# A change to a kernel

A Trainium2 kernel in raw Bass. Each change is traced through the code before it is run; then its result is given, and at the end why.

## The inputs

From the reference program:

~~~python
kernel_name = 'mk_cond_resid_d2_seqx_r8_9a8d7d'
~~~

The reference program's inputs, by name, type and shape:

~~~text
x: float32 [128, 32, 256]
itok_Bx257_0_4111: int32 [128, 257]
itok_B_37_3939: int32 [128]
itok_B_0_7: int32 [128]
fside_8xS_0: float32 [8, 32]
L0_cond_Wq: float32 [256, 256]
L0_cond_Wk: float32 [128, 256]
L0_cond_Wv: float32 [128, 256]
L0_cond_Wo: float32 [256, 256]
L0_cond_q_norm_scale: float32 [32]
L0_cond_k_norm_scale: float32 [32]
L0_cond_k_blocks: float32 [4112, 4, 16, 32]
L0_cond_v_blocks: float32 [4112, 4, 16, 32]
L1_cond_weights: float32 [8, 32, 32]
~~~

## The kernel

This version passes the check below. Parts that the changes do not touch are left out, as marked.

~~~python
from contextlib import ExitStack
import concourse.bass as bass
from concourse import mybir
ALU = mybir.AluOpType
ACT = mybir.ActivationFunctionType
AX = mybir.AxisListType.X
F32 = mybir.dt.float32
BF16 = mybir.dt.bfloat16
I32 = mybir.dt.int32
I16 = mybir.dt.int16
P = 128
B, T, D = 128, 32, 256
G, M, HD = 4, 2, 32
HALF = HD // 2
GH = G * HD
BLOCK = 16
NBLK = 257
CBLK = 16 * NBLK
WINDOW = 128
TILES = B * T // P
SEEN_AT = 7
K_SCATTERS, Q_SCATTERS = 14, 5
BT = P // T
ROW = 2 * GH
PAIR = 2
NR = 80
WIN = PAIR * NR
NSUB = 8
NW = 3
JW = WINDOW // BLOCK + 3
RB = BLOCK // PAIR
RING = 8
LAG = 1
GT = 4
NGRP = TILES // GT
SCALE = float(D) ** -0.5
EPS = 1e-6
BIG = 2.0 ** 100
MISS = 131072.0
MAGIC = 12582912.0
INV2PI = 0.15915494309189535
TWO_PI = (6.28125, 0.00193500518798828125, 3.019915981956753e-07)
HALF_PI = 1.5707963267948966
PI_IN = 3.1415925
CONST_COLS = [("iota", NBLK), ("upos", WIN), ("inv", HALF), ("jwin", JW), ("tcol", 1), ("batch", 1), ("oprow", RB), ("eps", 1),
              ("ident", P), ("dmask", T), ("blk1", P), ("bdm", BT), ("earlier", 5 * P)]
CO = {}
NCONST = 0
# ... lines 49 to 51 left out
def attention_kernel(nc, xT, x, table, p0, p0T, subj, wkvT, wqT, woT, qs, ks, cache, wsub, consts, sel4, out):
    blk_dram = nc.dram_tensor("block_scratch", [B, JW], F32, kind="Internal").ap()
    ws_dram = nc.dram_tensor("subject_scratch", [B, HD * (HD + 1)], F32, kind="Internal").ap()
    merged = nc.dram_tensor("merged_blocks", [B * NW * BLOCK, ROW], F32, kind="Internal").ap()
    mask_dram = nc.dram_tensor("mask_scratch", [TILES, T, BT, WIN], BF16, kind="Internal").ap()
    with ExitStack() as ctx:
        def sb(name, shape, dt=F32):
            return ctx.enter_context(nc.sbuf_tensor(name, shape, dt))
        def sem(name):
            return ctx.enter_context(nc.semaphore(name))
        bank = [ctx.enter_context(nc.psum_tensor(f"bank{i}", [P, 512], F32)) for i in range(8)]
        cst = sb("cst", [P, NCONST])
        sel4_sb = sb("sel4_sb", [BT, P])
        wkv = sb("wkv", [P, 2, 2 * GH])
        wq = sb("wq", [P, 2, 2 * GH])
# ... lines 67 to 95 left out
        gidx = sb("gidx", [NR, 2, B], I32)
        gcur = [sb(f"gcur{i}", [NR, 2, BT], I32) for i in range(2)]
        dabs = sb("dabs", [P, NW, BLOCK])
        sel16 = sb("sel16", [P, BLOCK])
        dst_bt = sb("dst_bt", [P, T])
        sidx = sb("sidx", [P, TILES], I32)
        subj_i = sb("subj_i", [P, 1], I32)
        small_i = sb("small_i", [BT, 2, TILES], I32)
        small = sb("small", [BT, 2, TILES])
        pos = sb("pos", [P, TILES])
        par = sb("par", [P, TILES])
# ... lines 107 to 114 left out
        ccss = {w: (sb(f"cc_{w}", [P, TILES, HD]), sb(f"ss_{w}", [P, TILES, HD])) for w in "kq"}
        mask = [sb(f"mask{i}", [P, BT, WIN], BF16) for i in range(2)]
        wsg = sb("wsg", [P, TILES, HD + 1])
        sq = sb("sq", [P, 2, GT * 2 * GH])
# ... lines 119 to 128 left out
        blk_st = [nrm_rb[:, :, :, :].rearrange("p a k n -> p (a k n)"),
                  kv_all[:, :, :, :, :].rearrange("p r a b c -> p (r a b c)")]
        qbd = [sb(f"qbd{i}", [P, BT, M, P]) for i in range(2)]
        tflat = trig[:, :, :, :].rearrange("p a t d -> p (a t d)")
        kT, sm, pr = ([tflat[:, (2 * a + i) * 2 * WIN:(2 * a + i + 1) * 2 * WIN].rearrange("p (m w) -> p m w", m=2)
                       for i in range(2)] for a in range(3))
        nmax = [sb(f"nmax{i}", [P, M]) for i in range(2)]
        pT = [sb(f"pT{i}", [P, PAIR, M, P]) for i in range(2)]
        rsum = [sb(f"rsum{i}", [P, BT * M]) for i in range(2)]
        rinv = sb("rinv", [P, BT * M])
        rdiag = rb[:, 0, 0:256].rearrange("p (a t) -> p a t", t=T)
        oT = rb[:, 0, 256:512].rearrange("p (m b t) -> p m b t", m=M, b=BT)
        rbc = rb[:, 0, 512:768].rearrange("p (a t) -> p a t", t=T)
        xin = [a[:, 0:D] for a in (tab, junk)]
        x1 = [nrm[:, i, 0:D] for i in range(2)]
        ob = [nrm[:, i, D:2 * D] for i in range(2)]
        wbd = [sb(f"wbd{i}", [P, BT, HD]) for i in range(2)]
        def c(name):
            return cst[:, CO[name][0]:CO[name][1]]
        ident = c("ident")
        cst_in = sem("cst_in")
# ... lines 150 to 198 left out
        old_in = [sem(f"old_in{i}") for i in range(RING)]
        win_in = [sem(f"win_in{i}") for i in range(RING)]
        gcur_done = sem("gcur_done")
        pool_passed = sem("pool_passed")
        dve_passed = sem("dve_passed")
        kt_ps = sem("kt_ps")
        kt_done = sem("kt_done")
        s_done = sem("s_done")
        sm_done = sem("sm_done")
        exp_done = sem("exp_done")
        pt_ps = sem("pt_ps")
        pt_done = sem("pt_done")
        pv_done = sem("pv_done")
        rinv_done = sem("rinv_done")
# ... lines 213 to 226 left out
        proj_bank = [(bank[a], bank[a + 1]) for a in (0, 2, 6)]
        def alone(eng, sem_):
            eng.sem_inc(sem_, 1)
        def sizes(cnt):
            heads = G if cnt < NGRP else 2 * G
            return cnt % 2, "k" if cnt < NGRP else "q", heads, GT * heads * HD, cnt % NGRP
        def rope_a(eng, cnt):
            k, w, heads, n, grp = sizes(cnt)
            eng.wait_ge(nrm_done, cnt + 1)
            if cnt >= 2:
                eng.wait_ge(rope_done, cnt - 1)
            a = nrm[:, k, 0:n].rearrange("p (t h d) -> p t h d", t=GT, h=heads)
            cc = ccss[w][0][:, grp * GT:(grp + 1) * GT, :].rearrange("p t (o d) -> p t o d", o=1)\
                .broadcast_to([P, GT, heads, HD])
            eng.tensor_tensor(ra[:, k, 0:n].rearrange("p (t h d) -> p t h d", t=GT, h=heads), a, cc, ALU.mult)\
                .then_inc(ra_done, 1)
        def runs(emit):
            def driver(eng):
                emit(0, True, False)
                with eng.Fori(1, B // 8 - 1) as it:
                    emit(it, False, False)
                emit(B // 8 - 1, False, True)
            return driver
        @block.sync
        def _(sp):
# ... lines 252 to 255 left out
            def load_xt(grp):
                sp.dma_start(qT[:, grp * GT:(grp + 1) * GT, :, :], xT[:, grp * GT:(grp + 1) * GT, :, :]).then_inc(xt_in[grp], 16)
# ... lines 258 to 268 left out
            sp.wait_ge(ws_stored, 16)
            for q in range(BT):
                sp.dma_start(wsg[q * HD:(q + 1) * HD, :, :],
                             ws_dram.rearrange("(i q) (c e) -> q c i e", q=BT, c=HD)[q]).then_inc(ws_in, 16)
            sp.wait_ge(blk_out[0], 16)
            for grp in range(6, NGRP):
                load_xt(grp)
            sp.wait_ge(mask_out, 16 * BT)
            def load_mask(tile, k):
                for g in range(G):
                    sp.dma_start(mask[k][g * T:(g + 1) * T, :, :].rearrange("t q w -> t (q w)"),
                                 mask_dram[bass.ds(tile, 1), :, :, :].rearrange("i t q w -> (i t) (q w)"))\
                        .then_inc(mask_in[k], 16)
            def load_x(tile, k):
                sp.dma_start(xin[k][:, :], x[bass.ts(tile, P), :]).then_inc(x_in[k], 16)
            def step(it, first, last_):
                for k in range(2):
                    tile = it * 2 + k
                    if not last_:
                        sp.wait_ge(sm_done, tile * 4 + 4)
                        load_mask(tile + 2, k)
                        sp.wait_ge(x1_done, tile + 1)
                        load_x(tile + 2, k)
                    sp.wait_ge(ob_done, tile + 1)
                    sp.dma_start(out[bass.ts(tile, P), :], ob[k][:, :]).then_inc(o_out[k], 16)
# ... lines 294 to 300 left out
        def _(pool):
# ... lines 302 to 309 left out
            def fetch_blocks(i, w):
                pool.indirect_dma_start(blk_st[i], None, cache.rearrange("(r a) c -> r (a c)", a=BLOCK),
                                        bass.IndirectOffsetOnAxis(ap=blk_i[:, w:w + 1], axis=0),
                                        bounds_check=CBLK - 1, oob_is_err=False).then_inc(blk_in[i], 16)
            def store_blocks(i, w):
                pool.wait_ge(blk_in[i], 16)
                pool.dma_start(merged.rearrange("(b w o) c -> b w (o c)", w=NW, o=BLOCK)[:, w, :], blk_st[i])\
                    .then_inc(blk_out[w], 16)
# ... lines 318 to 322 left out
            def tables(w, sc_):
                cc, ss = ccss[w]
                lo_b, hi_b = (sc_[:, h * HALF:(h + 1) * HALF].rearrange("p (o d) -> p o d", o=1)
                              .broadcast_to([P, TILES, HALF]) for h in range(2))
                pool.tensor_tensor(cc[:, :, 0:HALF], cs[:, :, :], lo_b, ALU.mult)
                pool.tensor_tensor(cc[:, :, HALF:HD], cs[:, :, :], hi_b, ALU.mult)
                pool.tensor_tensor(ss[:, :, 0:HALF], minus_sn[:, :, :], hi_b, ALU.mult)
                pool.tensor_tensor(ss[:, :, HALF:HD], sn[:, :, :], lo_b, ALU.mult).then_inc(rope_rdy, 1)
# ... lines 331 to 336 left out
            def scatter(i):
                if i % GT == 0:
                    pool.wait_ge(rope_done, i // GT + 1)
                    pool.wait_ge(vcopy, 2 * (i // GT) + 2)
                pool.indirect_dma_start(merged, bass.IndirectOffsetOnAxis(ap=sidx[:, i:i + 1], axis=0), kvn[:, i, :], None,
                                        bounds_check=B * NW * BLOCK - 1, oob_is_err=False).then_inc(scat, 16)
# ... lines 343 to 353 left out
            def gather_old(index, k):
                pool.indirect_dma_start(kv[k][0:NR, :, :, :].rearrange("p a b c -> p (a b c)"), None,
                                        cache.rearrange("(r a) c -> r (a c)", a=PAIR),
                                        bass.IndirectOffsetOnAxis(ap=index, axis=0),
                                        bounds_check=CBLK * RB - 1, oob_is_err=False).then_inc(old_in[k], 16)
            def gather_new(index, k):
                pool.indirect_dma_start(kv[k][0:NR, :, :, :].rearrange("p a b c -> p (a b c)"), None,
                                        merged.rearrange("(r a) c -> r (a c)", a=PAIR),
                                        bass.IndirectOffsetOnAxis(ap=index, axis=0),
                                        bounds_check=B * NW * RB - 1, oob_is_err=False).then_inc(win_in[k], 16)
            pool.wait_ge(gidx_rdy, 1)
            pool.wait_ge(zeroed, 8)
# ... lines 366 to 368 left out
            for n in range(RING - LAG):
                pool.wait_ge(old_in[n], 16)
                gather_new(gidx[:, 1, n:n + 1], n)
                if n + 4 < RING:
                    gather_old(gidx[:, 0, n + 4:n + 5], n + 4)
            def step(it, first, last_):
                for k in range(2):
                    tile = it * 2 + k
                    if not last_:
                        pool.wait_ge(gcur_done, tile + 1)
                    for j in range(4):
                        if not last_:
                            pool.wait_ge(pv_done, tile * 4 + (j + 1))
                            alone(pool, pool_passed)
                            gather_old(gcur[k][:, 0, j:j + 1], 4 * k + j)
                        if last_ and (k == 1 or j >= LAG):
                            continue
                        kn, jn = (k, j - LAG) if j >= LAG else (1 - k, j + 4 - LAG)
                        pool.wait_ge(old_in[4 * kn + jn], 16 * (it + (1 if kn > k else 2)))
                        alone(pool, pool_passed)
                        gather_new(gidx[:, 1, 4 + jn:5 + jn] if first and kn > k else gcur[kn][:, 1, jn:jn + 1], 4 * kn + jn)
            runs(step)(pool)
        @block.scalar
        def _(act):
# ... lines 393 to 400 left out
            NLOW = WINDOW // PAIR
            def masks(tiles):
                for i in tiles:
                    nc.scalar.activation(mrow[:, i, :, 0:NLOW], u2[:, :, 0:NLOW], ACT.Relu, bias=lo[:, i:i + 1], scale=-BIG)
                    nc.scalar.activation(mrow[:, i, :, NLOW:NR], u2[:, :, NLOW:NR], ACT.Relu, bias=hi[:, i:i + 1], scale=BIG)\
                        .then_inc(mrow_rdy, 1)
            def store_masks():
                act.wait_ge(mrow_rdy, TILES)
                for q in range(BT):
                    act.dma_start(mask_dram[:, :, q, :].rearrange("i t w -> t i w"),
                                  mrow[q * T:(q + 1) * T, :, :, :].rearrange("p i e n -> p i (e n)")).then_inc(mask_out, 16)
# ... lines 412 to 419 left out
            def root(grp_cnt, k, n):
                act.wait_ge(ss_done, grp_cnt + 1)
                nc.scalar.activation(rms[:, k, 0:n], ssum[:, k, 0:n], ACT.Sqrt, bias=c("eps"), scale=1.0 / HD)\
                    .then_inc(rms_done, 1)
            def squares(cnt):
                k = cnt % 2
                for h in range(2):
# ... lines 427 to 433 left out
                    if cnt < NGRP:
                        nc.scalar.activation(sq[:, k, h * 2 * GH:(h + 1) * 2 * GH].rearrange("p (t n) -> p t n", t=2),
                                             src[:, :, 0:GH], ACT.Square).then_inc(sq_done, 1)
                        nc.scalar.activation(kvn[:, slice(cnt * GT + 2 * h, cnt * GT + 2 * h + 2), GH:ROW], src[:, :, GH:2 * GH], ACT.Copy)\
                            .then_inc(vcopy, 1)
                    else:
                        nc.scalar.activation(sq[:, k, h * 4 * GH:(h + 1) * 4 * GH], ps[:, :], ACT.Square)\
                            .then_inc(sq_done, 1)
            def evac(grp):
                for h in range(2):
                    act.wait_ge(qt_ps, 2 * grp + h + 1)
                    nc.scalar.activation(qT[:, slice(grp * GT + 2 * h, grp * GT + 2 * h + 2), :, :].rearrange("p t m q -> p (t m q)"),
                                         bank[4 + h][:, :], ACT.Copy).then_inc(qt_done, 1)
            def clear_kv(i):
                act.wait_ge(blk_out[1], 16)
                act.wait_ge(blk_out[2], 16)
                zero = c("iota")[64:P, 0:1].broadcast_to([P - 64, RING // 4 * PAIR * ROW])
                nc.scalar.activation(kv_all[64:P, i * RING // 4:(i + 1) * RING // 4, :, :, :].rearrange("p r a b c -> p (r a b c)"),
                                     zero, ACT.Copy).then_inc(zeroed, 1)
# ... lines 453 to 455 left out
            for cnt in range(2 * NGRP):
# ... lines 457 to 462 left out
                if 8 <= cnt < 12:
                    clear_kv(cnt - 8)
                root(cnt, cnt % 2, GT * G if cnt < NGRP else GT * 2 * G)
                if cnt >= NGRP + 3:
                    evac(cnt - NGRP - 3)
            for grp in range(NGRP - 3, NGRP):
                evac(grp)
            def kt_evac(m, k):
                act.wait_ge(kt_ps, m + 1)
                nc.scalar.activation(kT[k][:, :, :].rearrange("p b (e n) -> p (b e) n", e=PAIR),
                                     bank[4][:, :].rearrange("p (b n) -> p b n", b=4)[:, :, 0:NR],
                                     ACT.Copy).then_inc(kt_done, 1)
            def make_qbd(tile, k, g):
                nc.scalar.activation(qbd[k][g * HD:(g + 1) * HD, :, :, g * T:(g + 1) * T],
                                     qT[g * HD:(g + 1) * HD, bass.ds(tile, 1), :, :].rearrange(
                                         "p o m (q t) -> p (o q) m t", q=BT), ACT.Copy, scale=-1.0).then_inc(qbd_done, 1)
            act.wait_ge(zeroed, 8)
            act.wait_ge(qt_done, NB1)
            for g in range(G):
                make_qbd(0, 0, g)
            kt_evac(0, 0)
            def step(it, first, last_):
                for j in range(8):
                    n = it * 8 + j
                    b2 = j % 2
                    act.wait_ge(sm_done, n + 1)
                    if not (first and j < 2):
                        act.wait_ge(pt_ps, n - 1)
                    if j % 4 == 0 and not first:
                        act.wait_ge(rinv_done, it * 2 + (j // 4 - 1))
                    for m in range(M):
                        col = (j % 4) * M + m
                        ins = nc.scalar.activation(pr[b2][:, m, :], sm[b2][:, m, :], ACT.Exp,
                                                   bias=nmax[b2][:, m:m + 1], scale=-1.0,
                                                   accum_out=rsum[j // 4][:, col:col + 1])
                    ins.then_inc(exp_done, 1)
                    if j % 2 == 0 and not (last_ and j == 6):
                        if not (first and j == 0):
                            act.wait_ge(s_done, n)
                        kt_evac(it * 4 + (j // 2 + 1), (j // 2 + 1) % 2)
                    if not (last_ and j >= 4):
                        if j % 4 == 0 and not (first and j == 0):
                            act.wait_ge(s_done, n)
                        for g in ((0,), (1, 2), (3,), ())[j % 4]:
                            make_qbd(it * 2 + (j // 4 + 1), (j // 4 + 1) % 2, g)
            runs(step)(act)
        @block.vector
        def _(dve):
            n_chain = [0]
            def link(ins):
                n_chain[0] += 1
                ins.then_inc(chain, 1)
                dve.wait_ge(chain, n_chain[0])
            V = nc.vector
# ... lines 517 to 549 left out
            def reduced(dest, shift):
                link(V.tensor_scalar(kk[:, :, :], ang[:, :, :], INV2PI, shift / (2 * 3.141592653589793), ALU.mult, ALU.add))
                link(V.tensor_scalar(kk[:, :, :], kk[:, :, :], MAGIC, None, ALU.add))
                link(V.tensor_scalar(kk[:, :, :], kk[:, :, :], MAGIC, None, ALU.subtract))
                link(V.scalar_tensor_tensor(dest[:, :, :], kk[:, :, :], -TWO_PI[0], ang[:, :, :], ALU.mult, ALU.add))
                link(V.scalar_tensor_tensor(dest[:, :, :], kk[:, :, :], -TWO_PI[1], dest[:, :, :], ALU.mult, ALU.add))
                link(V.scalar_tensor_tensor(dest[:, :, :], kk[:, :, :], -TWO_PI[2], dest[:, :, :], ALU.mult, ALU.add))
# ... lines 557 to 579 left out
            for w in range(NW):
                ins = V.tensor_scalar(seen[:, w, :, :], wrow[:, :, :].rearrange("p b j -> p j b"),
                                      blkw[:, JW - NW + w:JW - NW + w + 1], None, ALU.is_equal)
            ins.then_inc(seen_rdy, 1)
            dve.wait_ge(lost_ps, 1)
            V.tensor_scalar(final[:, :], bank[5][:, 0:NW * (BLOCK + 1)].rearrange("p (w o) -> p w o", w=NW)[:, :, BLOCK], 0.0,
                            None, ALU.is_equal)
            link(V.tensor_scalar(lost[:, :, :].rearrange("p w o -> p (w o)"), bank[5][:, 0:NW * (BLOCK + 1)], 0.0, MISS,
                                 ALU.is_gt, ALU.mult))
            V.tensor_copy(names[:, :, 0], final[:, :])
            V.tensor_scalar(names[:, :, 1], final[:, :], c("batch"), None, ALU.mult)
            link(V.tensor_tensor(names[:, :, 2], final[:, :], c("iota")[:, 0:NW], ALU.mult))
            dve.sem_inc(names_rdy, 1)
            dve.wait_ge(found_ps, 1)
            link(V.tensor_copy(found[:, :, :].rearrange("p j a -> p (j a)"), bank[4][:, 128:128 + 3 * JW]))
            link(V.scalar_tensor_tensor(entry[:, :], found[:, :, 1], float(NW), found[:, :, 2], ALU.mult, ALU.add))
            V.tensor_scalar(first_row[:, 0, 0:NW], entry[:, JW - NW:JW], float(BLOCK), None, ALU.mult)
            link(V.tensor_tensor(dabs[:, :, :], lost[:, :, 0:BLOCK],
                                 c("iota")[:, 0:BLOCK].rearrange("p (w o) -> p w o", w=1).broadcast_to([P, NW, BLOCK]), ALU.add))
            link(V.tensor_tensor(dabs[:, :, :], dabs[:, :, :],
                                 first_row[:, 0, 0:NW].rearrange("p (w o) -> p w o", o=1).broadcast_to([P, NW, BLOCK]), ALU.add))
            da = dabs[:, :, :].rearrange("p w o -> p (w o)")
            link(V.tensor_scalar(dst_bt[:, :], da[:, 0:T], sel16[:, 0:1], None, ALU.mult))
            for v in range(1, BLOCK):
                ins = V.scalar_tensor_tensor(dst_bt[:, :], da[:, v:v + T], sel16[:, v:v + 1], dst_bt[:, :], ALU.mult, ALU.add)
                if v < BLOCK - 1:
                    link(ins)
            ins.then_inc(dst_rdy, 1)
            def gather_rows():
                V.tensor_scalar(first_row[:, 0, :], found[:, :, 0], MISS, None, ALU.mult)
                link(V.tensor_scalar(first_row[:, 1, :], found[:, :, 0], -MISS, MISS, ALU.mult, ALU.add))
                for s_, at in enumerate((blkw, entry)):
                    ins = V.scalar_tensor_tensor(first_row[:, s_, :], at[:, :], float(RB), first_row[:, s_, :], ALU.mult, ALU.add)
                link(ins)
                o_b = c("oprow").rearrange("p (o r) -> p o r", o=1).broadcast_to([P, JW, RB])
                for s_ in range(2):
                    ins = V.tensor_tensor(rows88[:, s_, :].rearrange("p (j o) -> p j o", j=JW),
                                          first_row[:, s_, :].rearrange("p (j o) -> p j o", o=1).broadcast_to([P, JW, RB]),
                                          o_b, ALU.add)
                link(ins)
                link(V.tensor_scalar(rows[:, :, :], rows88[:, :, 0:NR], sel9[:, 0:1], None, ALU.mult))
                for v in range(1, RB + 1):
                    ins = V.scalar_tensor_tensor(rows[:, :, :], rows88[:, :, v:v + NR], sel9[:, v:v + 1], rows[:, :, :],
                                                 ALU.mult, ALU.add)
                    if v < RB:
                        link(ins)
                ins.then_inc(rows_rdy, 1)
            def sums(cnt):
                k, _, heads, n, grp = sizes(cnt)
                dve.wait_ge(sq_done, 2 * cnt + 2)
                V.tensor_reduce(ssum[:, k, 0:GT * heads], sq[:, k, 0:n].rearrange("p (a d) -> p a d", d=HD), AX, ALU.add)\
                    .then_inc(ss_done, 1)
            def invert(cnt):
                k, _, heads, _, _ = sizes(cnt)
                dve.wait_ge(rms_done, cnt + 1)
                V.reciprocal(rin[:, k, 0:GT * heads], rms[:, k, 0:GT * heads]).then_inc(rin_done, 1)
            def norm(cnt):
                k, _, heads, n, grp = sizes(cnt)
                dve.wait_ge(rin_done, cnt + 1)
                for h in range(2):
                    src = proj_bank[cnt % 3][h][:, :].rearrange("p (t a d) -> p t a d", t=2, d=HD)[:, :, 0:heads, :]
                    rv = rin[:, k, h * 2 * heads:(h + 1) * 2 * heads].rearrange("p (t a o) -> p t a o", t=2, o=1)\
                        .broadcast_to([P, 2, heads, HD])
                    ins = V.tensor_tensor(nrm[:, k, h * n // 2:(h + 1) * n // 2].rearrange("p (t a d) -> p t a d", t=2, d=HD),
                                          src, rv, ALU.mult)
                ins.then_inc(nrm_done, 1)
            def rope_b(cnt):
                k, w, heads, n, grp = sizes(cnt)
                if grp == 0:
                    dve.wait_ge(rope_rdy, 1 + cnt // NGRP)
                dve.wait_ge(nrm_done, cnt + 1)
                v4 = nrm[:, k, 0:n].rearrange("p (t a d) -> p t a d", t=GT, d=HD)
                o4 = rb[:, k, 0:n].rearrange("p (t a d) -> p t a d", t=GT, d=HD)
                ss = ccss[w][1][:, grp * GT:(grp + 1) * GT, :].rearrange("p t (o d) -> p t o d", o=1)
                for h in range(2):
                    ins = V.tensor_tensor(o4[:, :, :, h * HALF:(h + 1) * HALF], v4[:, :, :, (1 - h) * HALF:(2 - h) * HALF],
                                          ss[:, :, :, h * HALF:(h + 1) * HALF].broadcast_to([P, GT, heads, HALF]), ALU.mult)
                ins.then_inc(rb_done, 1)
            def roped(cnt):
                k, _, heads, n, grp = sizes(cnt)
                dve.wait_ge(rb_done, cnt + 1)
                dve.wait_ge(ra_done, cnt + 1)
                if cnt < NGRP:
                    dest = kvn[:, grp * GT:(grp + 1) * GT, 0:GH]
                else:
                    if grp >= 2:
                        dve.wait_ge(qt_ps, 2 * grp - 2)
                    dest = qr[:, k, :, :, :].rearrange("p t m q -> p t (m q)")
                V.tensor_tensor(dest, ra[:, k, 0:n].rearrange("p (t n) -> p t n", t=GT),
                                rb[:, k, 0:n].rearrange("p (t n) -> p t n", t=GT), ALU.add).then_inc(rope_done, 1)
            dve.wait_ge(blk_out[0], 16)
            sums(0)
            for cnt in range(2 * NGRP):
                invert(cnt)
                if cnt + 1 < 2 * NGRP:
                    sums(cnt + 1)
                norm(cnt)
                if cnt >= 1:
                    roped(cnt - 1)
                if cnt == 0:
                    dve.wait_ge(ws_stored, 16)
                rope_b(cnt)
                if cnt < NGRP:
                    rope_a(dve, cnt)
                if cnt == 0:
                    dve.wait_ge(dst_ps, 1)
                    V.tensor_copy(sidx[:, :], bank[5][:, 128:128 + TILES]).then_inc(sidx_rdy, 1)
                elif cnt == 4:
                    gather_rows()
                elif cnt == 8:
                    dve.wait_ge(rows_ps, 1)
                    V.tensor_copy(gidx[:, :, :].rearrange("p s b -> p (s b)"), bank[4][0:NR, 0:2 * B]).then_inc(gidx_rdy, 1)
            roped(2 * NGRP - 1)
            def pt_evac(n, k, free):
                dve.wait_ge(pt_ps, n + 1)
                if free is not None:
                    dve.wait_ge(pv_done, free)
                V.tensor_copy(pT[k][0:NR, :, :, :].rearrange("p e m q -> p (e m q)"), bank[2 + k][0:NR, :])\
                    .then_inc(pt_done, 1)
            def diag(tile, k):
                dve.wait_ge(exp_done, tile * 4 + 4)
                V.reciprocal(rinv[:, :], rsum[k][:, :]).then_inc(rinv_done, 1)
                dve.wait_ge(rinv_done, tile + 1)
                V.tensor_tensor(rdiag[:, :, :], c("dmask").rearrange("p (o t) -> p o t", o=1).broadcast_to([P, BT * M, T]),
                                rinv[:, :].rearrange("p (n o) -> p n o", o=1).broadcast_to([P, BT * M, T]), ALU.mult)\
                    .then_inc(rdiag_done, 1)
            def rbc_copy(tile):
                dve.wait_ge(pv_done, tile * 4 + 4)
                dve.wait_ge(r_done, tile + 1)
                V.tensor_copy(rbc[:, :, :].rearrange("p a t -> p (a t)"), bank[5][:, 256:512]).then_inc(rbc_done, 1)
            def normed(tile, k, wait_wo):
                rbc_copy(tile)
                dve.wait_ge(rbc_done, tile + 1)
                if wait_wo:
                    dve.wait_ge(wo_done, tile)
                V.tensor_tensor(oT[:, :, :, :].rearrange("p m b t -> p b m t"),
                                bank[5][:, 0:256].rearrange("p (b m t) -> p b m t", b=BT, m=M),
                                rbc[:, :, :].rearrange("p (b m) t -> p b m t", b=BT), ALU.mult).then_inc(on_done, 1)
            def residual(tile, k, it2):
                dve.wait_ge(wo_done, tile + 1)
                dve.wait_ge(x_in[k], it2)
                V.tensor_tensor(x1[k][:, :], bank[6][:, 0:D], xin[k][:, :], ALU.add).then_inc(x1_done, 1)
            def result(tile, k, stored):
                dve.wait_ge(l1_done, tile + 1)
                if stored is not None:
                    dve.wait_ge(o_out[k], stored)
                V.scalar_tensor_tensor(ob[k][:, :], bank[7][:, 0:D], wsg[:, bass.ds(tile, 1), HD:HD + 1].rearrange("p o d -> p (o d)"),
                                       x1[k][:, :], ALU.add, ALU.add).then_inc(ob_done, 1)
            def step(it, first, last_):
                for j in range(8):
                    n = it * 8 + j
                    b2 = j % 2
                    if j % 4 == 0:
                        dve.wait_ge(mask_in[j // 4], it * 64 + 64)
                    dve.wait_ge(s_done, n + 1)
                    if not (first and j < 2):
                        dve.wait_ge(exp_done, n - 1)
                    alone(dve, dve_passed)
                    for m in range(M):
                        ins = V.tensor_tensor_reduce(out=sm[b2][:, m, :], in0=bank[b2][:, m * WIN:(m + 1) * WIN],
                                                     in1=mask[j // 4][:, j % 4, :],
                                                     scale=SCALE, scalar=3.0e38, op0=ALU.add, op1=ALU.min,
                                                     accum_out=nmax[b2][:, m:m + 1])
                    ins.then_inc(sm_done, 1)
                    if j % 4 == 1 and not last_:
                        V.tensor_copy(gcur[j // 4][:, :, :], gidx[:, :, bass.ds(it * 8 + (4 * (j // 4) + RING), 4)])\
                            .then_inc(gcur_done, 1)
                    tl = it * 2 + (j // 4 - 1)
                    tk = (j // 4 + 1) % 2
                    tail = not (first and j < 4)
                    if j % 4 == 0 and tail:
                        diag(tl, tk)
                        make_wbd(tl, tk, not (isinstance(it, int) and tl <= 1))
                    if not (first and j == 0):
                        pt_evac(n - 1, (j - 1) % 2, None if first and j <= 2 else n - 2)
                    if not tail or j % 4 == 0:
                        continue
                    if j % 4 == 1:
                        normed(tl, tk, not (first and j < 8 and j // 4 == 1))
                    elif j % 4 == 2:
                        residual(tl, tk, 16 * (it + 1) if j > 4 else 16 * it)
                    else:
                        result(tl, tk, None if first else (16 * it if j > 4 else 16 * (it - 1)) if not isinstance(it, int)
                               else max(0, 16 * it if j > 4 else 16 * (it - 1)) or None)
            def make_wbd(tile, k, used):
                if used:
                    dve.wait_ge(l1_done, tile - 1)
                w = wsg[:, bass.ds(tile, 1), 0:HD].broadcast_to([P, BT, HD])
                m = c("bdm").rearrange("p (q o) -> p q o", o=1).broadcast_to([P, BT, HD])
                V.tensor_tensor(wbd[k][:, :, :], w, m, ALU.mult).then_inc(wbd_done, 1)
            dve.wait_ge(zeroed, 8)
            dve.wait_ge(ws_in, 16 * BT)
            step(0, True, False)
            step(1, False, False)
            with dve.Fori(2, B // 8 - 1) as it:
                step(it, False, False)
            step(B // 8 - 1, False, True)
            tl = TILES - 1
            diag(tl, 1)
            pt_evac(B - 1, 1, B - 2)
            make_wbd(tl, 1, True)
            normed(tl, 1, True)
            residual(tl, 1, 16 * (TILES // 2))
            result(tl, 1, 16 * (TILES // 2 - 1))
        @block.tensor
        def _(pe):
            mm = nc.tensor.matmul
            pe.wait_ge(small_rdy, 1)
            mm(bank[4][:, 0:2 * TILES], sel4_sb[:, :], small[:, :, :].rearrange("q a i -> q (a i)"),
               start=True, stop=True).then_inc(small_ps, 1)
            pe.wait_ge(w_in, 80)
            def project(cnt):
                w = wkv if cnt < NGRP else wq
                pe.wait_ge(xt_in[cnt % NGRP], 16)
                if cnt >= 3:
                    pe.wait_ge(nrm_done, cnt - 2)
                    pe.wait_ge(vcopy, 2 * min(cnt - 2, NGRP))
                    pe.wait_ge(sq_done, 2 * (cnt - 2))
                for h in range(2):
                    for t2 in range(2):
                        for c_ in range(2):
                            ins = mm(proj_bank[cnt % 3][h][:, t2 * 2 * GH:(t2 + 1) * 2 * GH],
                                     qT[:, cnt % NGRP * GT + 2 * h + t2, c_, :], w[:, c_, :],
                                     start=(c_ == 0), stop=(c_ == 1))
                    ins.then_inc(proj_done, 1)
            def q_transposes(grp, k):
                pe.wait_ge(rope_done, NGRP + grp + 1)
                for h in range(2):
                    if grp >= 1:
                        pe.wait_ge(qt_done, 2 * grp - 1 + h)
                    for t2 in range(2):
                        for m in range(M):
                            ins = nc.tensor.transpose(bank[4 + h][:, (t2 * M + m) * P:(t2 * M + m + 1) * P],
                                                      qr[:, k, 2 * h + t2, m, :], ident)
                    ins.then_inc(qt_ps, 1)
            for cnt in range(2):
                project(cnt)
            pe.wait_ge(same_rdy, 1)
            for w in range(NW):
                for w2 in range(NW):
                    ins = mm(bank[5][:, w * (BLOCK + 1):(w + 1) * (BLOCK + 1)], same[:, w2, w, :], cover[:, w2, :],
                             start=(w2 == 0), stop=(w2 == NW - 1))
            ins.then_inc(lost_ps, 1)
            pe.wait_ge(names_rdy, 1)
            pe.wait_ge(seen_rdy, 1)
            for j in range(JW):
                for w2 in range(NW):
                    ins = mm(bank[4][:, 128 + 3 * j:131 + 3 * j], seen[:, w2, j, :], names[:, w2, :],
                             start=(w2 == 0), stop=(w2 == NW - 1))
            ins.then_inc(found_ps, 1)
            pe.wait_ge(dst_rdy, 1)
            for q in range(BT):
                ins = mm(bank[5][q * T:(q + 1) * T, 128:128 + TILES], dst_bt[:, :],
                         ident.rearrange("p (i q) -> p q i", q=BT)[:, q, :], start=True, stop=True)
            ins.then_inc(dst_ps, 1)
            for cnt in range(2, 2 * NGRP):
                project(cnt)
                if cnt == NGRP - 1:
                    pe.wait_ge(rows_rdy, 1)
                    for s_ in range(2):
                        ins = nc.tensor.transpose(bank[4][0:NR, s_ * B:(s_ + 1) * B], rows[:, s_, :], ident)
                    ins.then_inc(rows_ps, 1)
                if cnt >= NGRP + 3:
                    q_transposes(cnt - NGRP - 3, (cnt - 3) % 2)
            for grp in range(NGRP - 3, NGRP):
                q_transposes(grp, grp % 2)
            def keys_t(slots, m, landed, free):
                if free is not None:
                    pe.wait_ge(kt_done, free)
                for i, s in enumerate(slots):
                    pe.wait_ge(win_in[s], landed)
                    for e in range(PAIR):
                        ins = nc.tensor.transpose(bank[4][:, (i * PAIR + e) * P:(i * PAIR + e + 1) * P],
                                                  kv[s][:, e, 0, :], ident)
                ins.then_inc(kt_ps, 1)
            def scores(j, n, tile, free):
                pe.wait_ge(kt_done, n_pair(n, j))
                pe.wait_ge(qbd_done, tile * G + G)
                if free is not None:
                    pe.wait_ge(sm_done, free)
                for m in range(M):
                    ins = mm(bank[j % 2][:, m * WIN:(m + 1) * WIN], qbd[(j // 4) % 2][:, j % 4, m, :],
                             kT[(j // 2) % 2][:, j % 2, :], start=True, stop=True)
                ins.then_inc(s_done, 1)
            def n_pair(n, j):
                return n_pairs[0] + (j // 2 + 1)
            n_pairs = [0]
            def pv(j, free):
                k = j % 2
                if free is not None:
                    pe.wait_ge(on_done, free)
                for e in range(PAIR):
                    for g in range(G):
                        ins = mm(bank[5][g * HD:(g + 1) * HD, (j % 4) * 64:(j % 4) * 64 + 64],
                                 kv[j][:, e, 1, g * HD:(g + 1) * HD], pT[k][:, e, :, g * T:(g + 1) * T],
                                 start=(e == 0), stop=(e == PAIR - 1))
                ins.then_inc(pv_done, 1)
            def recips(tile, free):
                pe.wait_ge(rdiag_done, tile + 1)
                if free:
                    pe.wait_ge(on_done, tile)
                mm(bank[5][:, 256:512], c("blk1"), rdiag[:, :, :].rearrange("p a t -> p (a t)"),
                   start=True, stop=True).then_inc(r_done, 1)
            def out_proj(tile, free):
                pe.wait_ge(on_done, tile + 1)
                if free:
                    pe.wait_ge(x1_done, tile)
                for m in range(M):
                    ins = mm(bank[6][:, 0:D], oT[:, m, :, :].rearrange("p b t -> p (b t)"), wo[:, m, :],
                             start=(m == 0), stop=(m == M - 1))
                ins.then_inc(wo_done, 1)
            def subject(tile, k, free):
                pe.wait_ge(x1_done, tile + 1)
                pe.wait_ge(wbd_done, tile + 1)
                if free:
                    pe.wait_ge(ob_done, tile)
                mm(bank[7][:, 0:D], wbd[k][:, :, :].rearrange("p a b -> p (a b)"), x1[k][:, :],
                   start=True, stop=True).then_inc(l1_done, 1)
            pe.wait_ge(qt_done, NB1)
            pe.wait_ge(zeroed, 8)
            keys_t((0, 1), 0, 16, None)
            n_pairs[0] = 0
            scores(0, 0, 0, None)
            def step(it, first, last_):
                for j in range(8):
                    n = it * 8 + j
                    if j % 2 == 0 and not (last_ and j == 6):
                        m = it * 4 + (j // 2 + 1)
                        nx = 16 * (it + 1) if j < 6 else 16 * (it + 2)
                        keys_t(((j + 2) % 8, (j + 3) % 8), m, nx, m)
                    if not (last_ and j == 7):
                        n_pairs[0] = it * 4 if j < 7 else it * 4 + 4
                        scores((j + 1) % 8, n + 1, it * 2 + (j + 1) // 4, None if first and j < 1 else n)
                    pe.wait_ge(exp_done, n + 1)
                    if not (first and j < 2):
                        pe.wait_ge(pt_done, n - 1)
                    for e in range(PAIR):
                        for m in range(M):
                            ins = nc.tensor.transpose(bank[2 + j % 2][0:NR, (e * M + m) * P:(e * M + m + 1) * P],
                                                      pr[j % 2][:, m, e * NR:(e + 1) * NR], ident)
                    ins.then_inc(pt_ps, 1)
                    tl = it * 2 + (j // 4 - 1)
                    tk = (j // 4 + 1) % 2
                    tail = not (first and j < 4)
                    if tail and j % 4 == 0:
                        recips(tl, not (first and j == 4))
                    if not (first and j == 0):
                        pe.wait_ge(pt_done, n)
                        pv((j - 1) % 8, tl + 1 if tail and j % 4 == 1 else None)
                    if tail and j % 4 == 1:
                        out_proj(tl, not (first and j == 5))
                    if tail and j % 4 == 2:
                        subject(tl, tk, not (first and j == 6))
            runs(step)(pe)
            tl = TILES - 1
            recips(tl, True)
            pe.wait_ge(pt_done, B)
            pv(7, None)
            out_proj(tl, True)
            subject(tl, 1, True)
def host_constants():
    import numpy as np
    v = {}
    p = np.arange(P)
    v["iota"] = np.tile(np.arange(NBLK), (P, 1))
    v["upos"] = np.tile((np.arange(PAIR)[:, None] + PAIR * np.arange(NR)[None, :]).ravel(), (P, 1))
    freq = np.float32(1) / np.power(np.float32(10000), np.arange(HALF, dtype=np.float32) / np.float32(HALF))
    v["inv"] = np.tile(freq, (P, 1))
    v["jwin"] = np.tile(np.arange(JW) - WINDOW // BLOCK, (P, 1))
    v["tcol"] = (p % T)[:, None]
    v["batch"] = p[:, None]
    v["oprow"] = np.tile(np.arange(RB), (P, 1))
    v["eps"] = np.full((P, 1), EPS)
    v["ident"] = np.eye(P)
    v["dmask"] = (p % T)[:, None] == np.arange(T)[None, :]
    v["blk1"] = (p // T)[:, None] == (p // HD)[None, :]
    v["bdm"] = (p // T)[:, None] == np.arange(BT)[None, :]
    v["earlier"] = np.concatenate([p[None, :] <= p[:, None]] * 2 + [p[None, :] < p[:, None]] * 3, axis=1)
    consts = np.concatenate([np.asarray(v[n], np.float32) for n, _ in CONST_COLS], axis=1)
    sel4 = (np.arange(BT)[:, None] == (p // T)[None, :]).astype(np.float32)
    return np.ascontiguousarray(consts), sel4
def kernel(x, itok_Bx257_0_4111, itok_B_37_3939, itok_B_0_7, fside_8xS_0, L0_cond_Wq, L0_cond_Wk, L0_cond_Wv,
           L0_cond_Wo, L0_cond_q_norm_scale, L0_cond_k_norm_scale, L0_cond_k_blocks, L0_cond_v_blocks,
           L1_cond_weights):
    import numpy as np
    import concourse.bacc as bacc
    from concourse.bass_utils import run_bass_kernel_spmd as run
    a = np.asarray
    xf = a(x).reshape(B * T, D)
    kb = a(L0_cond_k_blocks).transpose(0, 2, 1, 3).reshape(CBLK, BLOCK, GH)
    vb = a(L0_cond_v_blocks).transpose(0, 2, 1, 3).reshape(CBLK, BLOCK, GH)
    cache = np.concatenate([kb, vb], axis=2).reshape(CBLK * BLOCK, ROW)
    wq = a(L0_cond_Wq).reshape(G, M, HD, D).transpose(1, 0, 2, 3).reshape(M * GH, D).T
    wkv = np.concatenate([a(L0_cond_Wk), a(L0_cond_Wv)], axis=0).T
    wo = a(L0_cond_Wo).reshape(D, G, M, HD).transpose(2, 1, 3, 0).reshape(M * GH, D)
    wsub = np.concatenate([a(L1_cond_weights), a(fside_8xS_0)[:, :, None]], axis=2).reshape(NSUB, HD * (HD + 1))
    consts, sel4 = host_constants()
    ins = {
        "xT": xf.reshape(TILES, P, 2, P).transpose(3, 0, 2, 1), "x": xf, "table": a(itok_Bx257_0_4111), "p0": a(itok_B_37_3939),
        "p0T": a(itok_B_37_3939).reshape(TILES, BT).T, "subj": a(itok_B_0_7),
        "wkvT": wkv, "wqT": wq, "woT": wo, "qs": a(L0_cond_q_norm_scale), "ks": a(L0_cond_k_norm_scale),
        "cache": cache, "wsub": wsub, "consts": consts, "sel4": sel4,
    }
    nc = bacc.Bacc("TRN2", target_bir_lowering=False, num_devices=1)
    arrays, args = {}, []
    for name, v in ins.items():
        v = np.ascontiguousarray(v)
        arrays[f"in_{name}"] = v
        args.append(nc.dram_tensor(f"in_{name}", v.shape, mybir.dt.from_np(v.dtype), kind="ExternalInput").ap())
    out = nc.dram_tensor("out", (B * T, D), F32, kind="ExternalOutput").ap()
    attention_kernel(nc, *args, out)
    r = run(nc, [arrays], core_ids=[0])
    return r.results[0]["out"].reshape(B, T, D)
~~~

## The check

Each version is built for the chip and then run in the instruction-level simulator with its race detector on. The run must end, and the outputs must be finite and agree with the reference within bounds. A version can fail by a data race, a semaphore race, a deadlock, NaN or inf, wrong values, a read of memory that it has not written, or a refusal by the build. The simulator fills memory that was never written with NaN and refuses most reads of bytes that still belong to an earlier tile.

## Change 1, to the kernel above

~~~diff
--- before.py
+++ after.py
@@ -843,7 +843,7 @@
                     q_transposes(cnt - NGRP - 3, (cnt - 3) % 2)
             for grp in range(NGRP - 3, NGRP):
                 q_transposes(grp, grp % 2)
-            def keys_t(slots, m, landed, free):
+            def keys_t(slots, landed, free):
                 if free is not None:
                     pe.wait_ge(kt_done, free)
                 for i, s in enumerate(slots):
@@ -852,8 +852,8 @@
                         ins = nc.tensor.transpose(bank[4][:, (i * PAIR + e) * P:(i * PAIR + e + 1) * P],
                                                   kv[s][:, e, 0, :], ident)
                 ins.then_inc(kt_ps, 1)
-            def scores(j, n, tile, free):
-                pe.wait_ge(kt_done, n_pair(n, j))
+            def scores(j, n, pair, tile, free):
+                pe.wait_ge(kt_done, pair + 1)
                 pe.wait_ge(qbd_done, tile * G + G)
                 if free is not None:
                     pe.wait_ge(sm_done, free)
@@ -861,11 +861,9 @@
                     ins = mm(bank[j % 2][:, m * WIN:(m + 1) * WIN], qbd[(j // 4) % 2][:, j % 4, m, :],
                              kT[(j // 2) % 2][:, j % 2, :], start=True, stop=True)
                 ins.then_inc(s_done, 1)
-            def n_pair(n, j):
-                return n_pairs[0] + (j // 2 + 1)
-            n_pairs = [0]
-            def pv(j, free):
+            def pv(n, j, free):
                 k = j % 2
+                pe.wait_ge(pt_done, n)
                 if free is not None:
                     pe.wait_ge(on_done, free)
                 for e in range(PAIR):
@@ -897,19 +895,18 @@
                    start=True, stop=True).then_inc(l1_done, 1)
             pe.wait_ge(qt_done, NB1)
             pe.wait_ge(zeroed, 8)
-            keys_t((0, 1), 0, 16, None)
-            n_pairs[0] = 0
-            scores(0, 0, 0, None)
+            keys_t((0, 1), 16, None)
+            scores(0, 0, 0, 0, None)
             def step(it, first, last_):
                 for j in range(8):
                     n = it * 8 + j
-                    if j % 2 == 0 and not (last_ and j == 6):
-                        m = it * 4 + (j // 2 + 1)
-                        nx = 16 * (it + 1) if j < 6 else 16 * (it + 2)
-                        keys_t(((j + 2) % 8, (j + 3) % 8), m, nx, m)
+                    tl = it * 2 + (j // 4 - 1)
+                    tk = (j // 4 + 1) % 2
+                    tail = not (first and j < 4)
+                    if j % 4 != 1 and not (first and j == 0):
+                        pv(n, (j - 1) % 8, None)
                     if not (last_ and j == 7):
-                        n_pairs[0] = it * 4 if j < 7 else it * 4 + 4
-                        scores((j + 1) % 8, n + 1, it * 2 + (j + 1) // 4, None if first and j < 1 else n)
+                        scores((j + 1) % 8, n + 1, it * 4 + (j + 1) // 2, it * 2 + (j + 1) // 4, None if first and j < 1 else n)
                     pe.wait_ge(exp_done, n + 1)
                     if not (first and j < 2):
                         pe.wait_ge(pt_done, n - 1)
@@ -918,14 +915,12 @@
                             ins = nc.tensor.transpose(bank[2 + j % 2][0:NR, (e * M + m) * P:(e * M + m + 1) * P],
                                                       pr[j % 2][:, m, e * NR:(e + 1) * NR], ident)
                     ins.then_inc(pt_ps, 1)
-                    tl = it * 2 + (j // 4 - 1)
-                    tk = (j // 4 + 1) % 2
-                    tail = not (first and j < 4)
+                    if j % 2 == 0 and not (last_ and j == 6):
+                        keys_t(((j + 2) % 8, (j + 3) % 8), 16 * (it + 1) if j < 6 else 16 * (it + 2), it * 4 + (j // 2 + 1))
                     if tail and j % 4 == 0:
                         recips(tl, not (first and j == 4))
-                    if not (first and j == 0):
-                        pe.wait_ge(pt_done, n)
-                        pv((j - 1) % 8, tl + 1 if tail and j % 4 == 1 else None)
+                    if j % 4 == 1:
+                        pv(n, (j - 1) % 8, tl + 1 if tail else None)
                     if tail and j % 4 == 1:
                         out_proj(tl, not (first and j == 5))
                     if tail and j % 4 == 2:
@@ -933,8 +928,7 @@
             runs(step)(pe)
             tl = TILES - 1
             recips(tl, True)
-            pe.wait_ge(pt_done, B)
-            pv(7, None)
+            pv(B, 7, None)
             out_proj(tl, True)
             subject(tl, 1, True)
 def host_constants():
~~~

### Trace

1. The diff, in order.
 - `keys_t` loses its unused parameter `m`. It touches bank 4, `kt_done`, `win_in`, `kt_ps`.
 - `scores` takes `pair` and waits `kt_done >= pair + 1`, in place of `n_pair` and `n_pairs`. It touches banks 0 and 1, kT, qbd.
 - `pv` takes `n` and contains `pe.wait_ge(pt_done, n)`. It touches bank 5, pT, kv, `pv_done`.
 - The prologue calls are rewritten.
 - In `step`, `pv` moves to the front when `j % 4 != 1`. `keys_t` moves from before `scores` to after the probability transposes, and `recips` therefore follows `pv` at `j % 4 == 0`.
 - The tail calls `pv(B, 7, None)`.

2. Arguments and names. Prologue: `scores(0, 0, 0, 0, None)` waits `kt_done >= 1`, as `0 + (0 // 2 + 1)` did. In `step`, `it * 4 + (j + 1) // 2` plus 1 gives 4it+1 at j=0, 4it+2 at j=1 and 2, 4it+3 at j=3 and 4, 4it+4 at j=5 and 6, and 4it+5 at j=7. The old form, `n_pairs[0] + ((j+1)%8)//2 + 1` with 4it or 4it+4, gives the same. `keys_t(slots, landed, free)` receives 16(it+1) or 16(it+2) and 4it + j//2 + 1, equal to the old `nx` and `m`. The final `pv` waits `pt_done >= 128`. No printed line still uses `n_pair`. The new values are the same kind of sums on `it` as before, so the Fori trips can form them.

3. First trip by hand. j=0: no pv; scores item 1 (`kt_done >= 1`); `exp_done >= 1`; transposes into bank 2, `pt_ps` = 1; `keys_t((2, 3), 16, 1)`, `kt_ps` = 2. ACT at j=0 does exp 0 before `kt_evac(1, 1)` waits `kt_ps >= 2`, so PE's wait on exp 0 does not need the late `keys_t`. j=1: scores item 2 waits `kt_done >= 2`, supplied by that evacuation; then transposes, then `pv(1, 0, None)` waits `pt_done >= 1`. DVE step 1 needs `s_done >= 2` and evacuates item 0. j=2: `pv(2, 1, None)` comes first and waits `pt_done >= 2`; DVE step 2 needs `s_done >= 3`, issued at PE j=1, and `pt_ps >= 2`, also from j=1.

4. Can the early pv form a cycle? At a middle step n, `pv` waits `pt_done >= n`, which is DVE step n. That step needs `s_done >= n+1` (scores item n, PE step n-1), `exp_done >= n-1`, `pt_ps >= n` (PE step n-1) and `pv_done >= n-2`, while n-1 pvs are already issued. Nothing there comes from PE step n. At `j % 4 == 0`, `diag` stands before `pt_evac` and needs `exp_done >= n`. ACT reaches exp n-1 after the `kt_evac` of step n-2, whose `kt_ps` comes from the end of PE step n-2. `make_wbd` wants `l1_done >= tile - 1`, which is an earlier tile's `subject`. The chain is closed.

5. Does late `keys_t` starve ACT? ACT's `kt_evac` at even j waits `kt_ps >= 4it + j//2 + 2`, raised at the end of PE step j. PE reaches it after `exp_done >= n+1`, and ACT increments that before the evacuation. Exp n itself needs `sm_done >= n+1` from DVE step n and `pt_ps >= n-1`; at j%4==0 it also needs an earlier tile's `rinv_done`. The `make_qbd` of g=3 follows `kt_evac` at j%4==2, and its first reader is scores at j%4==3, one PE step later. All are available.

6. The pool ring. Slots 0 and 1 for it+1 are needed at j=6: slot 1's `gather_new` follows `pv_done >= 8it+3`, and PE has issued 8it+6. Slots 2 and 3 at j=0 need at most 8it-3, with 8it issued. Slots 4 and 5 at j=2 need 8it-1. Slots 6 and 7 at j=4: slot 7 needs `pv_done >= 8it+1` and `gcur_done >= 2it+1` from DVE j=1; PE has 8it+4. Overwrites: `gather_old` of slot s waits for the pv of that slot, and that slot's transposes stand earlier on PE. The Trainium skill's tensor page says matmuls start and end in program order, so `pv_done` covers them.

7. Bank 4 and kT. `keys_t` still waits `kt_done >= m` before refilling bank 4, so ACT's read of pair m-1 is finished. `kt_evac` into kT waits `s_done >= n`, which covers items n-2 and n-1 of the old pair. The move alters neither guard.

8. Bank 5 is the riskiest place. The order is now pv item 3 of a tile, then `recips` on columns 256:512, where it was the reverse. Could DVE read the bank while PE writes? `rbc_copy` waits both `pv_done >= 4*tile + 4` and `r_done >= tile + 1`, so it starts after both writes in either order. The next writer is `pv` at j%4==1 (item 0 of the next tile), with `tl + 1` on `on_done`, which `normed` raises after its last read. The pvs at j%4 of 2, 3 and 0 pass None, but come behind that pv on PE; `normed` of this tile is over and the next has not begun. At first, j=1, `tail` is false and there is no earlier tile.

9. Could `recips` with start=True spoil a partial sum? The Trainium skill's PSUM page says it clears written bits over the bank and quadrants but not data. Each pv group (e=0, e=1) is opened and closed inside one call, per quadrant and 64 columns, so no group is open at `recips`. Values stand.

10. pT and banks 2, 3. Evacuation of item n-1 waits `pv_done >= n-2`, the reader of item n-3 in the same pT. Transposes of item n wait `pt_done >= n-1`, clearing item n-2's bank. Banks 0, 1: scores n+1 wait `sm_done >= n`. These waits stay.

11. Tile tail. PE j%4==1: pv waits `on_done`; DVE step j%4==1 needs scores of PE step j%4==0 and pts issued there, then `normed` with `wo_done >= tile`, an earlier `out_proj`. `out_proj` follows. DVE `residual` at j%4==2 comes after its `pt_evac`, so PE's front pv at j%4==2 is served before it. `subject` gets `x1_done`; `result` at step 3 needs `l1_done`, and its `pt_evac` again precedes it.

12. Last trip (it=15): j=6 skips `keys_t`; j=7 skips scores and runs `pv(127, 6, None)` first, then transposes item 127. After it, `recips(31, True)` waits on `diag(31)` with `exp_done >= 128`, and `pv(B, 7, None)` follows. Total `pv_done` is 128, `kt_ps` 64, `s_done` 128, as waited for.

13. Weighing: counts are unchanged, each moved instruction keeps its waits, and no cycle appears. Hidden lines are outside the diff. The riskiest new access is pv before `recips` in bank 5, closed by `rbc_copy`'s pair of waits and by pv's `on_done >= tl + 1` at j%4==1. A pass is expected.

Verdict before the run: it passes the check (chance of passing: 95 in 100).

### Result

The version failed with a data race.

~~~text
RaceCondition: Single-core race (core 0)
WRITE(gcur0) without proper synchronization with prior op READ(gcur0) that updates old_in3 to 32, but this WRITE only waited on old_in3 >= 16.
Prior Instruction I-453 :  PL DMACopy out=[dt.float32@kv_all_set+1536:[[4096, 80], [1, 512]]] in=[dt.float32@in_cache_set:[[512, 32896], [1, 512]], dt.int32@gcur0_set+3:[[8, 80], [1, 1]], R[Pool_val_32895_451]] queue=qPoolDynamic mode=Copy oob_is_err=False cce_op=AluOpType.bypass single_packet=False ant_dge_precooked=False  update:S[old_in3]+=16
Current Instruction I-1669 : DVE TensorCopy out=[dt.int32@gcur0_set:[[8, 80], [1, 8]]] in=[dt.int32@gidx_set+16:[[256, 80], [128, 2], [1, 4]]]  update:S[gcur_done]++1
~~~

## Trying a fix

The message pairs DVE's `gcur[0]` copy with Pool's `gather_old` through `gcur[0][:, 0, 3]`, which lifts `old_in3` to 32. With `it` = 1, j=1, the copy waits `s_done >= 10`. Scores item 9 used to follow PE step 8's `keys_t((2, 3), ...)`, whose `win_in[3] >= 32` implies Pool's `old_in[3] >= 32`. The change put that call after the scores, so the guard vanished. `gcur[1]` at j=5 lost slots 6 and 7 the same way, and the index reads of `gather_new` are exposed too. Each copy must follow its four slots' landed gathers. Copying at `j % 4 == 2` supplies this: those scores, issued at PE j=1 or j=5, follow the moved `keys_t` of j=0 or j=4. It needs no new wait and keeps the change's PE order.

~~~diff
--- before.py
+++ after.py
@@ -742,5 +742,5 @@
                                                      accum_out=nmax[b2][:, m:m + 1])
                     ins.then_inc(sm_done, 1)
-                    if j % 4 == 1 and not last_:
+                    if j % 4 == 2 and not last_:
                         V.tensor_copy(gcur[j // 4][:, :, :], gidx[:, :, bass.ds(it * 8 + (4 * (j // 4) + RING), 4)])\
                             .then_inc(gcur_done, 1)
~~~

At j=2 and j=6 the score wait covers all four slots of the overwritten index tile. The slice and `gcur_done` count stay, since `j // 4` is unchanged. The risk is a later `gcur_done`: Pool gets it at DVE j=2, before slot 7's keys at PE j=4 and slots 0 and 1 at j=6; the j=6 copy feeds slots 2 and 3 at the next j=0. None of these closes a cycle, so a pass is likely unless another lost order was hidden. Chance of passing: 91 in 100.

The patched version passed the check.

The pass confirms that copying at `j % 4 == 2` removes the reported race and closes no cycle; the patched version was not run on a chip. It cures the fault; `gcur_done` now rises one DVE step later. In the forecast, "feeds slots 2 and 3" is wrong: the j=6 copy fills `gcur[1]`, the indices of slots 4 to 7. Of the two slots named, only slot 3's `gather_new` follows the `gcur_done` wait that this copy serves; slot 2's, at k=0, j=3, precedes it.

## Why change 1 failed

The rule comes from the code: an index tile may be refilled only after every gather that takes its indices has finished. No DVE wait names those gathers. The protection was transitive, through PE's `win_in` wait standing ahead of the `s_done` increment that DVE awaits; `alone(dve, dve_passed)` orders nothing among them.

A chip could be harmed: a delayed slot 3 gather could take item 19's indices in place of item 11's, since no printed wait holds DVE back until that gather is done.

The trace in hindsight. Step 6 is where the fault was passed over. It checks the ring for starvation and for overwritten kv slots ("`gather_old` of slot s waits for the pv of that slot"), but uses `gcur_done` only as a supply to Pool. The reverse direction, DVE overwriting `gcur` while Pool's gathers still read it, appears in no step.

Step 13 then says "each moved instruction keeps its waits". That is true but insufficient: it assumes no other engine relied on `keys_t`'s `win_in` wait standing ahead of the `s_done` increment.

The printed code showed it. Before the copy at n=9, DVE also waits `exp_done >= 8`, and the `mask_in[0]` wait stands one step earlier, at n=8; neither covers the missing slots. The slot counts in step 6 and the pair counts in step 2 recount correctly.

To carry over. When an instruction that waits is moved behind another instruction's semaphore increment on the same engine, list every engine awaiting that increment and check which buffers it reads or overwrites on the strength of the moved wait, small index tiles included.
